# A change to a kernel

A Trainium2 kernel in Tile for eight cores. Each change is traced through the code before it is run; then its result is given, and at the end why.

## The inputs

From the reference program:

~~~python
kernel_name = 'mk_decoder_preln_d1_seqx_r4_ddf99a'
~~~

The reference program's inputs, by name, type and shape, before any split over the cores:

~~~text
x: bfloat16 [16, 256, 256]
ctx_1024: bfloat16 [16, 256, 256]
L0_attn_w_qkv: bfloat16 [256, 768]
L0_attn_w_out: bfloat16 [256, 256]
L0_xattn_igate_kernel: bfloat16 [768, 4]
L0_xattn_igate_bias: bfloat16 [4]
L0_xattn_fgate_kernel: bfloat16 [768, 4]
L0_xattn_fgate_bias: bfloat16 [4]
L0_xattn_outnorm_scale: bfloat16 [256]
L0_ffn_centroids: bfloat16 [16, 256]
L0_ffn_expert_biases: bfloat16 [16]
L0_ffn_Wr: bfloat16 [16, 256, 256]
L0_ffn_br: bfloat16 [16, 256]
L0_ffn_Ws: bfloat16 [2, 256, 256]
L0_ffn_bs: bfloat16 [2, 256]
~~~

## The kernel

This version passes the check below. Parts that the changes do not touch are left out, as marked.

~~~python
import ml_dtypes
import numpy as np
import concourse.bass as bass
import concourse.tile as tile
from concourse import mybir
F32 = mybir.dt.float32
BF16 = mybir.dt.bfloat16
ALU = mybir.AluOpType
ACT = mybir.ActivationFunctionType
# ... lines 10 to 15 stand in the diff
        "x": (core, None, None),
        "ctx_1024": (core, None, None),
        "L0_ffn_Wr": (core, None, None),
    }
def _tables():
    inv = (1.0 / np.float32(10000.0) ** (np.arange(0, 16, 2, dtype=np.float32) / np.float32(16))).astype(np.float32)
    freqs = np.outer(np.arange(256, dtype=np.float32), inv).astype(np.float32)
    ct = np.repeat(np.cos(freqs), 2, axis=1)
    st = np.repeat(np.sin(freqs), 2, axis=1)
# ... lines 25 to 46 stand in the diff
    wqkv, wout = ins["L0_attn_w_qkv"], ins["L0_attn_w_out"]
    wig, big_, wfg, bfg = (ins["L0_xattn_igate_kernel"], ins["L0_xattn_igate_bias"], ins["L0_xattn_fgate_kernel"], ins["L0_xattn_fgate_bias"])
    osc = ins["L0_xattn_outnorm_scale"]
    cen, eb = ins["L0_ffn_centroids"], ins["L0_ffn_expert_biases"]
# ... lines 51 to 68 stand in the diff
        wq_sb = C.tile([P, 2, 768], BF16, name="wq_sb")
        nc.scalar.dma_start(out=wq_sb[:], in_=wqkv.rearrange("(c p) n -> p c n", p=P))
        ca = C.tile([P, 256], BF16, name="ca")
        nc.sync.dma_start(out=ca[:], in_=d_ca[:])
        S.preload_act_table_set("natural_log_exp_and_others")
        cst = C.tile([P, 256], F32, name="cst")
        nc.sync.dma_start(out=cst[:], in_=d_cs[:])
        nc.sync.dma_start(out=x_sb[:, 2:4, :], in_=xv[:, 2:4, :])
        wr_sb = C.tile([P, 2, 2, 256], BF16, name="wr_sb")
# ... lines 78 to 89 stand in the diff
        gbrow = C.tile([1, 8], BF16, name="gbrow")
        nc.sync.dma_start(out=gbrow[:, 0:4], in_=bfg.rearrange("(o h) -> o h", o=1))
        nc.sync.dma_start(out=gbrow[:, 4:8], in_=big_.rearrange("(o h) -> o h", o=1))
        osc_row = C.tile([1, 256], BF16, name="osc_row")
        nc.sync.dma_start(out=osc_row[:], in_=osc.rearrange("(o d) -> o d", o=1))
        ws_sb = C.tile([P, 2, 2, 256], BF16, name="ws_sb")
        nc.sync.dma_start(out=ws_sb[:], in_=Ws.rearrange("e (c p) d -> p e c d", p=P))
# ... lines 97 to 102 left out
        bss = C.tile([2, 256], BF16, name="bss")
        nc.sync.dma_start(out=bss[:], in_=bs[:, :])
# ... lines 105 to 112 stand in the diff
        V.memset(one_c[:], 1.0)
        ones_row = C.tile([1, 256], BF16, name="ones_row")
# ... lines 115 to 131 stand in the diff
            G.memset(g4[:].rearrange("p b c -> p (b c)").bitcast(F32), 0.0)
            g4s.append(g4)
        m2f = []
        for t in range(4):
            m = C.tile([P, 8], F32, name=f"m2f{t}")
            G.memset(m[:], 3.0e38)
            m2f.append(m)
        def rstd_of(src_tiles, n, tag):
            mv = W.tile([P, n, 2], F32, name=f"mv{tag}", tag=f"mv{tag}")
            for i, s in enumerate(src_tiles):
                st = W.tile([P, 6], F32, name="bnst", tag="bnst", bufs=4)
# ... lines 143 to 145 left out
            S.activation(out=ln[:], in_=mv[:, :, 1], func=ACT.Ln, bias=eps[:])
            rs = W.tile([P, n], F32, name=f"rs{tag}", tag=f"rs{tag}")
            S.activation(out=rs[:], in_=ln[:], func=ACT.Exp, scale=-0.5)
            return mv, rs
        wrt_my = C.tile([P, 2, 2, 256], BF16, name="wrt_my")
        wrt = C.tile([P, 8, 1024], BF16, name="wrt")
        def wprep():
            for e in range(2):
                pt = tr_tile([P, 2, 256])
# ... lines 155 to 161 stand in the diff
                    wrt[:], wrt_my[:].rearrange("p e c o -> p (e c o)"), remote_sem=recv, repeat="R p f -> S p R f"
                )
                cc.wait_inc(recv, inc, acquire=[wrt[:]])
        wpad = C.tile([P, 2, 32, 32], BF16, name="wpad")
        wqh = wq_sb[:, :, 0:512].rearrange("p c (h d) -> p c h d", d=16)
        def pad_weights(hs, copy):
            copy(out=wpad[:, :, hs, 0:16], in_=wqh[:, :, hs, :])
            for r in range(2):
                copy(out=wpad[:, :, hs, 16 + r : 32 : 2], in_=wqh[:, :, hs, 1 - r : 16 : 2])
        xnT = C.tile([P, 2, 512], BF16, name="xnT")
        kT = C.tile([P, 4, 512], BF16, name="kT")
        qT1 = C.tile([P, 4, 512], BF16, name="qT1")
        x1 = C.tile([P, 4, 256], F32, name="x1")
        x2 = C.tile([P, 4, 256], F32, name="x2")
        oscb = C.tile([P, 256], BF16, name="oscb")
        ctxT = C.tile([P, 2, 512], BF16, name="ctxT")
        wsT = C.tile([P, 2, 256], BF16, name="wsT")
        cenT = C.tile([P, 2, 16], BF16, name="cenT")
        wg8 = C.tile([P, 4, 8], BF16, name="wg8")
        def front_ln(b):
            Ts = (2 * b, 2 * b + 1)
            mv, rs = rstd_of([x_sb[:, t, :] for t in Ts], 2, "a")
            pt = tr_tile([P, 2, 256])
            for i, t in enumerate(Ts):
                xn = W.tile([P, 256], BF16, name="xn", tag="xn", bufs=2)
                V.tensor_scalar(out=xn[:], in0=x_sb[:, t, :], scalar1=mv[:, i, 0:1], scalar2=rs[:, i : i + 1], op0=ALU.subtract, op1=ALU.mult)
                for c in range(2):
                    T.transpose(pt[:, c, i * 128 : i * 128 + 128], xn[:, c * 128 : c * 128 + 128], ident)
            S.copy(out=xnT[:, :, b * 256 : b * 256 + 256], in_=pt[:])
        def front_qkv(b):
            Ts = (2 * b, 2 * b + 1)
# ... lines 193 to 221 stand in the diff
            V.memset(mneg[:].rearrange("p a b c -> p (a b c)").bitcast(F32), 0.0)
            for g in range(4):
                for jp in range(2):
                    ps = sc_tile()
                    for jj in range(2):
                        j = 2 * jp + jj
                        r = slice(32 * j, 32 * j + 32)
                        T.matmul(ps[:, jj, 0:128], lhsT=qT1[r, g, o : o + 128], rhs=kT[r, g, o : o + 128], start=True, stop=False, skip_group_check=True)
                        T.matmul(ps[:, jj, 128:384], lhsT=qT1[r, g, o + 128 : o + 256], rhs=kT[r, g, o : o + 256], start=False, stop=False, skip_group_check=True)
                    for jj in range(2):
                        dst = ps[:, jj, 0:512].rearrange("p (a m) -> p a m", a=2)[:, :, 0:128]
                        T.matmul(dst, lhsT=ident, rhs=mnat2, start=False, stop=True, skip_group_check=True)
                    h = 4 * g + 2 * jp
                    V.tensor_reduce(out=mneg[:, 0, 0, h : h + 2], in_=ps[:, :, 0:128], axis=AX.X, op=ALU.max, negate=True)
                    V.tensor_reduce(out=mneg[:, 1, 0, h : h + 2], in_=ps[:, :, 128:384], axis=AX.X, op=ALU.max, negate=True)
            V.tensor_copy(out=mneg[:, :, 1:4, 0:16], in_=mneg[:, :, 0:1, 0:16].to_broadcast([P, 2, 3, 16]))
            pt = tr_tile([P, 256])
            for i in range(2):
                T.transpose(pt[:, i * 128 : i * 128 + 128], mneg[:, i].rearrange("p a c -> p (a c)"), ident)
# ... lines 241 to 299 stand in the diff
            V.tensor_reduce(out=mx[:, 0:1], in_=rr, axis=AX.X, op=ALU.max)
            V.tensor_reduce(out=mx[:, 1:2], in_=rr, axis=AX.X, op=ALU.min)
            pm = tr_tile([1, 2, 128])
            for k in range(2):
                T.transpose(pm[:, k, :], mx[:, k : k + 1], ident)
            m2 = W.tile([1, 2], F32, name="m2", tag="m2")
            V.tensor_reduce(out=m2[:, 0:1], in_=pm[:, 0, :], axis=AX.X, op=ALU.max)
            V.tensor_reduce(out=m2[:, 1:2], in_=pm[:, 1, :], axis=AX.X, op=ALU.min)
            lo = W.tile([1, 1], F32, name="lo", tag="lo")
            V.tensor_scalar(out=lo[:], in0=m2[:, 1:2], scalar1=1e-25, scalar2=None, op0=ALU.is_lt)
# ... lines 310 to 343 stand in the diff
            V.tensor_copy(out=cenT[:], in_=pt[:])
        qTs = [C.tile([P, 2, 256], BF16, name=f"mq{b}") for b in range(2)]
        def mlstm_q(b):
            Ts = (2 * b, 2 * b + 1)
            mv, rs = rstd_of([x1[:, t, :] for t in Ts], 2, "b")
            pt = tr_tile([P, 2, 256])
            for i, t in enumerate(Ts):
                xn = W.tile([P, 256], BF16, name="xn", tag="xn", bufs=2)
                V.tensor_scalar(out=xn[:], in0=x1[:, t, :], scalar1=mv[:, i, 0:1], scalar2=rs[:, i : i + 1], op0=ALU.subtract, op1=ALU.mult)
# ... lines 353 to 442 stand in the diff
            V.tensor_tensor(out=ss[:], in0=ss[:], in1=r[:], op=ALU.mult)
            V.tensor_tensor(out=ss[:], in0=ss[:], in1=r[:], op=ALU.mult)
            S.activation(out=ss[:], in_=ss[:], func=ACT.Ln, scale=1.0 / 64, bias=eps[:])
# ... lines 446 to 455 stand in the diff
        osb = C.tile([P, 4, 256], BF16, name="osb")
        oall = C.tile([P, 4, 8, 256], BF16, name="oall")
        def moe(t):
            mv, rs = rstd_of([x2[:, t, :]], 1, "c")
            ub = W.tile([P, 256], BF16, name="ub", tag="ub")
            V.tensor_scalar(out=ub[:], in0=x2[:, t, :], scalar1=mv[:, 0, 0:1], scalar2=rs[:], op0=ALU.subtract, op1=ALU.mult)
            s1 = W.tile([P, 2], F32, name="s1", tag="s1")
            G.tensor_scalar(out=s1[:, 0:1], in0=rs[:], scalar1=1.0, scalar2=None, op0=ALU.add)
            G.tensor_tensor(out=s1[:, 1:2], in0=rs[:], in1=mv[:, 0, 0:1], op=ALU.mult)
            xu = W.tile([P, 256], F32, name="xu", tag="xu")
            G.tensor_scalar(out=xu[:], in0=x2[:, t, :], scalar1=s1[:, 0:1], scalar2=s1[:, 1:2], op0=ALU.mult, op1=ALU.subtract)
            pt = tr_tile([P, 2, 128])
# ... lines 468 to 476 left out
            sc = W.tile([P, 16], F32, name="scr", tag="scr")
# ... lines 478 to 495 left out
            po = mm_tile([P, 256])
# ... lines 497 to 500 left out
            for k in range(2):
# ... lines 502 to 516 left out
                for e8 in range(8):
                    e_ = 8 * k + e8
                    for c in range(2):
                        off = (e_ % 2) * 512 + c * 256
                        T.matmul(po[:], lhsT=gu[:, e8, c, :], rhs=wrt[:, e_ // 2, off : off + 256], start=False, stop=e_ == 15 and c == 1)
            V.tensor_tensor(out=osb[:, t, :], in0=po[:], in1=xu[:], op=ALU.add)
        def gather(t):
            with tc.collective(replica_groups=[list(range(8))], shared_outs=[oall[:, t]], sems=1) as cc:
                (recv,) = cc.sems
                inc = cc.remote_dma_broadcast_einops(oall[:, t], osb[:, t, :], remote_sem=recv, repeat="R p f -> S p R f")
                cc.wait_inc(recv, inc, acquire=[oall[:, t]])
            b, i = divmod(t, 2)
            ov = out.rearrange("(r b) (t p) d -> t b p r d", b=2, p=P)
            nc.sync.dma_start(out=ov[i, b], in_=oall[:, t])
# ... lines 531 to 557 stand in the diff
~~~

## The check

Each version is built for the chip and then run in the instruction-level simulator with its race detector on. The run must end, and the outputs must be finite and agree with the reference within bounds. A version can fail by a data race, a semaphore race, a deadlock, NaN or inf, wrong values, a read of memory that it has not written, or a refusal by the build. The simulator fills memory that was never written with NaN and refuses most reads of bytes that still belong to an earlier tile. Tile gives a tile its slot at its first write; tiles of one tag take their slots in the order in which the code first writes them, while other ready work may be reordered; a deadlock over slots is found when the kernel is built.

## Change 1, to the kernel above

~~~diff
--- before.py
+++ after.py
@@ -10,6 +10,7 @@
 AX = mybir.AxisListType
 P = 128
 BIG = 1.0e30
+NWARM = 10
 def input_shard_spec():
     core = ("core_a", "core_b", "hbm")
     return {
@@ -25,22 +26,20 @@
     st[:, 0::2] *= -1.0
     cs = np.tile(np.concatenate([ct.T, st.T], axis=0), (4, 1))
     i = np.arange(128)
-    nid = np.zeros((128, 4), np.float32)
-    nid[:4] = -np.eye(4)
     ntri = np.where(i[:, None] <= i[None, :], -1.0, 0.0)
-    ff = np.concatenate([ntri, -np.ones((128, 128)), nid], axis=1).astype(np.float32)
+    nid = -np.eye(8, dtype=np.float32)
     ident = np.eye(128, dtype=np.float32)
     perm = ((i[:, None] // 32 == i[None, :] // 32) & (i[:, None] % 16 == i[None, :] % 16)).astype(np.float32)
     mnat = np.where(i[None, :] <= i[:, None], 0.0, -BIG)
     mtr = np.where(i[None, :] >= i[:, None], 0.0, -BIG)
-    hcol = np.zeros((128, 4), np.float32)
-    for h in range(4):
+    hcol = np.zeros((128, 8), np.float32)
+    for h in range(8):
         for j in range(2):
             hcol[32 * j + h, h] = 1.0
     cenb = ident - (i[:, None] // 64 == i[None, :] // 64) / 64.0
     ca = np.concatenate([ident, perm], axis=1).astype(ml_dtypes.bfloat16)
-    cb = np.concatenate([mnat, mnat, mtr, mtr, cenb, hcol], axis=1).astype(ml_dtypes.bfloat16)
-    return cs.astype(np.float32), ff, ca, cb
+    cb = np.concatenate([mnat, mnat, mtr, mtr, cenb, ntri, -np.ones((128, 128)), hcol], axis=1).astype(ml_dtypes.bfloat16)
+    return cs.astype(np.float32), nid, ca, cb
 def kernel(tc, ins, outs):
     nc = tc.nc
     x, ctx = ins["x"], ins["ctx_1024"]
@@ -51,18 +50,19 @@
     Wr, br, Ws, bs = ins["L0_ffn_Wr"], ins["L0_ffn_br"], ins["L0_ffn_Ws"], ins["L0_ffn_bs"]
     out = outs[0]
     V, S, G, T = nc.vector, nc.scalar, nc.gpsimd, nc.tensor
-    cs_np, ff_np, ca_np, cb_np = _tables()
+    cs_np, nid_np, ca_np, cb_np = _tables()
     d_cs = nc.inline_tensor(cs_np, name="c_cs")
-    d_ff = nc.inline_tensor(ff_np, name="c_ff")
+    d_nid = nc.inline_tensor(nid_np, name="c_nid")
     d_ca = nc.inline_tensor(ca_np, name="c_ca")
     d_cb = nc.inline_tensor(cb_np, name="c_cb")
     with tc.sbuf_pool(name="cst", bufs=1) as C, tc.sbuf_pool(name="wk", bufs=2) as W, tc.psum_pool(name="ps", bufs=2) as PS:
         def sc_tile(shape=(P, 2, 512)):
             return PS.tile(list(shape), F32, name="sc", tag="sc", bufs=2)
+        one_bank = ["g", 4]
         def tr_tile(shape, dt=BF16):
-            return PS.tile(shape, dt, name="tr", tag="g", bufs=4)
+            return PS.tile(shape, dt, name="tr", tag=one_bank[0], bufs=one_bank[1])
         def mm_tile(shape):
-            return PS.tile(shape, F32, name="mm", tag="g", bufs=4)
+            return PS.tile(shape, F32, name="mm", tag=one_bank[0], bufs=one_bank[1])
         x_sb = C.tile([P, 4, 256], BF16, name="x_sb")
         xv = x.rearrange("b (t p) d -> p (b t) d", p=P)
         nc.sync.dma_start(out=x_sb[:, 0:2, :], in_=xv[:, 0:2, :])
@@ -78,12 +78,12 @@
         nc.sync.dma_start(out=wr_sb[:], in_=Wr.rearrange("e (c p) d -> p e c d", p=P))
         ctx_sb = C.tile([P, 4, 256], BF16, name="ctx_sb")
         nc.sync.dma_start(out=ctx_sb[:], in_=ctx.rearrange("b (t p) d -> p (b t) d", p=P))
-        cb = C.tile([P, 644], BF16, name="cb")
+        cb = C.tile([P, 904], BF16, name="cb")
         nc.sync.dma_start(out=cb[:], in_=d_cb[:])
         wo_sb = C.tile([P, 2, 256], BF16, name="wo_sb")
         nc.sync.dma_start(out=wo_sb[:], in_=wout.rearrange("(c p) n -> p c n", p=P))
-        ff = C.tile([P, 260], F32, name="ff")
-        nc.sync.dma_start(out=ff[:], in_=d_ff[:])
+        nid8 = C.tile([8, 8], F32, name="nid8")
+        nc.sync.dma_start(out=nid8[:], in_=d_nid[:])
         wg_sb = C.tile([P, 6, 2, 4], BF16, name="wg_sb")
         nc.sync.dma_start(out=wg_sb[:, :, 0, :], in_=wfg.rearrange("(c p) n -> p c n", p=P))
         nc.sync.dma_start(out=wg_sb[:, :, 1, :], in_=wig.rearrange("(c p) n -> p c n", p=P))
@@ -105,8 +105,8 @@
         ident, perm = ca[:, 0:128], ca[:, 128:256]
         mnat2 = cb[:, 0:256].rearrange("p (a m) -> p a m", a=2)
         mtr2 = cb[:, 256:512].rearrange("p (a m) -> p a m", a=2)
-        cenb, hcol = cb[:, 512:640], cb[:, 640:644]
-        ntri, nones, nid4 = ff[:, 0:128], ff[:, 128:256], ff[0:4, 256:260]
+        cenb, hcol = cb[:, 512:640], cb[:, 896:904]
+        ntri2, ntri, nones = cb[:, 640:896], cb[:, 640:768], cb[:, 768:896]
         eps = C.tile([P, 1], F32, name="eps")
         V.memset(eps[:], 1e-5)
         one_c = C.tile([P, 1], F32, name="one_c")
@@ -115,17 +115,28 @@
         G.memset(ones_row[:], 1.0)
         half_row = C.tile([2, 128], BF16, name="half_row")
         G.memset(half_row[:], 0.5)
-        onesf = C.tile([4, 256], F32, name="onesf")
+        onesf = C.tile([8, 256], F32, name="onesf")
         G.memset(onesf[:], 1.0)
         vaug = C.tile([P, 4, 16, 17], BF16, name="vaug")
         G.memset(vaug[:, :, :, 16:17], 1.0)
-        vc = C.tile([P, 4, 4, 65], BF16, name="vc")
-        G.memset(vc[:, :, :, 64:65], 1.0)
-        mrow = []
-        for b in range(2):
-            mr = C.tile([P, 256], BF16, name=f"mrow{b}")
-            G.memset(mr[:].bitcast(F32), 0.0)
-            mrow.append(mr)
+        vc = C.tile([P, 4, 4, 64], BF16, name="vc")
+        ones_col = C.tile([P, 1], BF16, name="ones_col")
+        V.memset(ones_col[:], 1.0)
+        mr = C.tile([P, 256], BF16, name="mr")
+        G.memset(mr[:].bitcast(F32), 0.0)
+        lfh = C.tile([P, 2, 20], BF16, name="lfh")
+        G.memset(lfh[:].rearrange("p a b -> p (a b)").bitcast(F32), 0.0)
+        lfl = C.tile([P, 2, 20], BF16, name="lfl")
+        G.memset(lfl[:].rearrange("p a b -> p (a b)").bitcast(F32), 0.0)
+        wgi = C.tile([P, 4, 2, 8], BF16, name="wgi")
+        G.memset(wgi[:].rearrange("p a b c -> p (a b c)").bitcast(F32), 0.0)
+        gbi = C.tile([1, 2, 8], BF16, name="gbi")
+        G.memset(gbi[:].rearrange("p a b -> p (a b)").bitcast(F32), 0.0)
+        junk = C.tile([P, 512], BF16, name="junk")
+        V.memset(junk[:].bitcast(F32), 0.0)
+        pw = mm_tile([P, 512])
+        for k in range(NWARM):
+            T.matmul(pw[:], lhsT=junk[:, 0:128], rhs=junk[:], start=True, stop=True)
         g4s, ngs = [], []
         for t in range(4):
             g4 = C.tile([P, 4, 32], BF16, name=f"g4{t}")
@@ -155,7 +166,7 @@
                 for dc in range(2):
                     for oc in range(2):
                         T.transpose(pt[:, dc, oc * 128 : oc * 128 + 128], wr_sb[:, e, oc, dc * 128 : dc * 128 + 128], ident)
-                S.copy(out=wrt_my[:, e, :, :], in_=pt[:])
+                V.tensor_copy(out=wrt_my[:, e, :, :], in_=pt[:])
             with tc.collective(replica_groups=[list(range(8))], shared_outs=[wrt[:]], sems=1) as cc:
                 (recv,) = cc.sems
                 inc = cc.remote_dma_broadcast_einops(
@@ -193,29 +204,32 @@
             o = b * 256
             qcs = W.tile([P, 4, 256], BF16, name="qcs", tag="qcs")
             csb = cst[:].unsqueeze(1).to_broadcast([P, 2, 256])
-            for hb, dst in ((16, kT[:, :, o : o + 256]), (0, qcs[:])):
-                pp = sc_tile((P, 4, 256))
-                for g2 in range(2):
-                    for g in (2 * g2, 2 * g2 + 1):
+            for g2 in range(2):
+                gs = slice(2 * g2, 2 * g2 + 2)
+                for hb, dst in ((0, qcs[:, gs, :]), (16, kT[:, gs, o : o + 256])):
+                    pp = mm_tile([P, 2, 256])
+                    for k in range(2):
+                        h0 = hb + 8 * g2 + 4 * k
                         for c in range(2):
                             T.matmul(
-                                pp[:, g, :],
-                                lhsT=wpad[:, c, hb + 4 * g : hb + 4 * g + 4, :].rearrange("p h d -> p (h d)"),
+                                pp[:, k, :],
+                                lhsT=wpad[:, c, h0 : h0 + 4, :].rearrange("p h d -> p (h d)"),
                                 rhs=xnT[:, c, o : o + 256],
                                 start=c == 0,
                                 stop=c == 1,
                             )
-                    V.tensor_tensor(out=dst[:, 2 * g2 : 2 * g2 + 2, :], in0=pp[:, 2 * g2 : 2 * g2 + 2, :], in1=csb, op=ALU.mult)
+                    V.tensor_tensor(out=dst, in0=pp[:], in1=csb, op=ALU.mult)
             for g2 in range(2):
                 pr = mm_tile([P, 2, 256])
                 for k in range(2):
                     T.matmul(pr[:, k, :], lhsT=perm, rhs=qcs[:, 2 * g2 + k, :], start=True, stop=True)
                 S.copy(out=qT1[:, 2 * g2 : 2 * g2 + 2, o : o + 256], in_=pr[:])
-            pv = mm_tile([P, 2, 256])
-            for i, t in enumerate(Ts):
-                for c in range(2):
-                    T.matmul(pv[:, i, :], lhsT=xnT[:, c, t * 128 : t * 128 + 128], rhs=wq_sb[:, c, 512:768], start=c == 0, stop=c == 1)
-            S.copy(out=vaug[:, Ts[0] : Ts[0] + 2, :, 0:16], in_=pv[:].rearrange("p i (h d) -> p i h d", d=16))
+                if g2 == 0:
+                    pv = mm_tile([P, 2, 256])
+                    for i, t in enumerate(Ts):
+                        for c in range(2):
+                            T.matmul(pv[:, i, :], lhsT=xnT[:, c, t * 128 : t * 128 + 128], rhs=wq_sb[:, c, 512:768], start=c == 0, stop=c == 1)
+                    S.copy(out=vaug[:, Ts[0] : Ts[0] + 2, :, 0:16], in_=pv[:].rearrange("p i (h d) -> p i h d", d=16))
         def true_max(b):
             o = b * 256
             mneg = W.tile([P, 2, 4, 32], BF16, name="mneg", tag="mneg", bufs=1)
@@ -241,59 +255,77 @@
             mT = W.tile([P, 256], BF16, name="mT", tag="mT", bufs=1)
             V.tensor_copy(out=mT[:], in_=pt[:])
             return mT
-        def attn_group(b, g, oacc, mT):
+        def scores(b, s_, mT=None):
+            o = b * 256
+            g, jp = divmod(s_, 2)
+            ps = sc_tile()
+            for jj in range(2):
+                j = 2 * jp + jj
+                h = 4 * g + j
+                r = slice(32 * j, 32 * j + 32)
+                last = mT is None
+                kw = {} if last else {"skip_group_check": True}
+                T.matmul(ps[:, jj, 0:256], lhsT=kT[r, g, o : o + 128], rhs=qT1[r, g, o : o + 256], start=True, stop=last, **kw)
+                T.matmul(ps[:, jj, 256:384], lhsT=kT[r, g, o + 128 : o + 256], rhs=qT1[r, g, o + 128 : o + 256], start=last, stop=last, **kw)
+                if not last:
+                    one_h = ident[r, 32 * j + h : 32 * j + h + 1].to_broadcast([32, 128])
+                    T.matmul(ps[:, jj, 0:256], lhsT=one_h, rhs=mT[r, :], start=False, stop=False, skip_group_check=True)
+                    T.matmul(ps[:, jj, 256:384], lhsT=one_h, rhs=mT[r, 128:256], start=False, stop=True, skip_group_check=True)
+            return ps
+        def probs(ps):
+            pT = W.tile([P, 2, 512], BF16, name="pT", tag="pT", bufs=4)
+            S.activation(out=pT[:, :, 0:384], in_=ps[:, :, 0:384], func=ACT.Exp, scale=0.25)
+            dg = pT[:].rearrange("p j (a m) -> p j a m", a=2)[:, :, :, 0:128]
+            G.affine_select(out=dg, in_=dg, pattern=[[0, 2], [0, 2], [1, 128]], compare_op=ALU.is_ge, fill=0.0, base=0, channel_multiplier=-1)
+            return pT
+        ria = [C.tile([P, 2, 16], F32, name=f"ria{b}") for b in range(2)]
+        oaccs, ons = {}, {}
+        def pv_step(b, s_, pT):
             t0, t1_ = 2 * b, 2 * b + 1
-            o = b * 256
-            pss = []
-            for jp in range(2):
-                ps = sc_tile()
-                for jj in range(2):
-                    j = 2 * jp + jj
-                    h = 4 * g + j
-                    r = slice(32 * j, 32 * j + 32)
-                    last = mT is None
-                    kw = {} if last else {"skip_group_check": True}
-                    T.matmul(ps[:, jj, 0:256], lhsT=kT[r, g, o : o + 128], rhs=qT1[r, g, o : o + 256], start=True, stop=last, **kw)
-                    T.matmul(ps[:, jj, 256:384], lhsT=kT[r, g, o + 128 : o + 256], rhs=qT1[r, g, o + 128 : o + 256], start=last, stop=last, **kw)
-                    if not last:
-                        one_h = ident[r, 32 * j + h : 32 * j + h + 1].to_broadcast([32, 128])
-                        T.matmul(ps[:, jj, 0:256], lhsT=one_h, rhs=mT[r, :], start=False, stop=False, skip_group_check=True)
-                        T.matmul(ps[:, jj, 256:384], lhsT=one_h, rhs=mT[r, 128:256], start=False, stop=True, skip_group_check=True)
-                pss.append(ps)
-            for jp in range(2):
-                ps = pss[jp]
-                pT = W.tile([P, 2, 512], BF16, name="pT", tag="pT", bufs=4)
-                S.activation(out=pT[:, :, 0:384], in_=ps[:, :, 0:384], func=ACT.Exp, scale=0.25)
-                dg = pT[:].rearrange("p j (a m) -> p j a m", a=2)[:, :, :, 0:128]
-                G.affine_select(out=dg, in_=dg, pattern=[[0, 2], [0, 2], [1, 128]], compare_op=ALU.is_ge, fill=0.0, base=0, channel_multiplier=-1)
-                for jj in range(2):
-                    h = 4 * g + 2 * jp + jj
-                    hh = h % 8
-                    T.matmul(oacc[:, 0, hh, :], lhsT=pT[:, jj, 0:128], rhs=vaug[:, t0, h, :], start=True, stop=True)
-                    T.matmul(oacc[:, 1, hh, :], lhsT=pT[:, jj, 128:256], rhs=vaug[:, t0, h, :], start=True, stop=False)
-                    T.matmul(oacc[:, 1, hh, :], lhsT=pT[:, jj, 256:384], rhs=vaug[:, t1_, h, :], start=False, stop=True)
-        ria = [C.tile([P, 2, 16], F32, name=f"ria{b}") for b in range(2)]
-        def attn(b, mT=None):
-            Ts = (2 * b, 2 * b + 1)
-            on = W.tile([P, 2, 16, 16], BF16, name="on", tag="on")
-            for half in range(2):
-                oacc = mm_tile([P, 2, 8, 17])
-                for gg in range(2):
-                    attn_group(b, 2 * half + gg, oacc, mT)
+            if s_ % 4 == 0:
+                oaccs[b] = mm_tile([P, 2, 8, 17])
+            if s_ == 0:
+                ons[b] = W.tile([P, 2, 16, 16], BF16, name="on", tag="on")
+            oacc = oaccs[b]
+            for jj in range(2):
+                h = 2 * s_ + jj
+                hh = h % 8
+                T.matmul(oacc[:, 0, hh, :], lhsT=pT[:, jj, 0:128], rhs=vaug[:, t0, h, :], start=True, stop=True)
+                T.matmul(oacc[:, 1, hh, :], lhsT=pT[:, jj, 128:256], rhs=vaug[:, t0, h, :], start=True, stop=False)
+                T.matmul(oacc[:, 1, hh, :], lhsT=pT[:, jj, 256:384], rhs=vaug[:, t1_, h, :], start=False, stop=True)
+            if s_ % 4 == 3:
+                half = s_ // 4
                 hs = slice(8 * half, 8 * half + 8)
                 ri = ria[b][:, :, hs]
                 V.reciprocal(out=ri, in_=oacc[:, :, :, 16])
-                V.tensor_tensor(out=on[:, :, hs, :], in0=oacc[:, :, :, 0:16], in1=ri.unsqueeze(3).to_broadcast([P, 2, 8, 16]), op=ALU.mult)
-            for i, t in enumerate(Ts):
-                pt = tr_tile([P, 2, 128])
-                for c in range(2):
-                    T.transpose(pt[:, c, :], on[:, i, 8 * c : 8 * c + 8, :].rearrange("p h d -> p (h d)"), ident)
-                oT = W.tile([P, 2, 128], BF16, name="oT", tag="oT")
-                S.copy(out=oT[:], in_=pt[:])
-                pa = mm_tile([P, 256])
-                for c in range(2):
-                    T.matmul(pa[:], lhsT=oT[:, c, :], rhs=wo_sb[:, c, :], start=c == 0, stop=c == 1)
-                V.tensor_tensor(out=x1[:, t, :], in0=pa[:], in1=x_sb[:, t, :], op=ALU.add)
+                V.tensor_tensor(out=ons[b][:, :, hs, :], in0=oacc[:, :, :, 0:16], in1=ri.unsqueeze(3).to_broadcast([P, 2, 8, 16]), op=ALU.mult)
+        oTs = {}
+        def out_tr(b, i):
+            t = 2 * b + i
+            pt = tr_tile([P, 2, 128])
+            for c in range(2):
+                T.transpose(pt[:, c, :], ons[b][:, i, 8 * c : 8 * c + 8, :].rearrange("p h d -> p (h d)"), ident)
+            oTs[t] = W.tile([P, 2, 128], BF16, name="oT", tag="oT", bufs=4)
+            if b == 0:
+                V.tensor_copy(out=oTs[t][:], in_=pt[:])
+            else:
+                S.copy(out=oTs[t][:], in_=pt[:])
+        def out_proj(b, i):
+            t = 2 * b + i
+            pa = mm_tile([P, 256])
+            for c in range(2):
+                T.matmul(pa[:], lhsT=oTs[t][:, c, :], rhs=wo_sb[:, c, :], start=c == 0, stop=c == 1)
+            V.tensor_tensor(out=x1[:, t, :], in0=pa[:], in1=x_sb[:, t, :], op=ALU.add)
+        def redo(b):
+            one_bank[:] = ["sc", 2]
+            mT = true_max(b)
+            for s_ in range(8):
+                pv_step(b, s_, probs(scores(b, s_, mT)))
+            for i in range(2):
+                out_tr(b, i)
+                out_proj(b, i)
+            mlstm_q(b)
+            one_bank[:] = ["g", 4]
         def unsafe_flag(b):
             mx = W.tile([P, 2], BF16, name="mx", tag="mx")
             rr = ria[b][:].rearrange("p a h -> p (a h)")
@@ -310,34 +342,37 @@
             fl = W.tile([1, 1], mybir.dt.int32, name="fl", tag="fl")
             V.scalar_tensor_tensor(out=fl[:], in0=m2[:, 0:1], scalar=1e15, in1=lo[:], op0=ALU.is_gt, op1=ALU.max)
             return fl
-        def prep_a():
-            for b in range(2):
-                pt = tr_tile([P, 2, 256])
-                for i in range(2):
-                    for c in range(2):
-                        T.transpose(pt[:, c, i * 128 : i * 128 + 128], ctx_sb[:, 2 * b + i, c * 128 : c * 128 + 128], ident)
-                S.copy(out=ctxT[:, :, b * 256 : b * 256 + 256], in_=pt[:])
+        def prep_ctxT(b):
+            pt = tr_tile([P, 2, 256])
+            for i in range(2):
+                for c in range(2):
+                    T.transpose(pt[:, c, i * 128 : i * 128 + 128], ctx_sb[:, 2 * b + i, c * 128 : c * 128 + 128], ident)
+            V.tensor_copy(out=ctxT[:, :, b * 256 : b * 256 + 256], in_=pt[:])
+        def prep_vc(b):
+            pv = mm_tile([P, 2, 256])
+            for i in range(2):
+                for c in range(2):
+                    tk = slice((2 * b + i) * 128, (2 * b + i) * 128 + 128)
+                    T.matmul(pv[:, i, c * 128 : c * 128 + 128], lhsT=ctxT[:, c, tk], rhs=cenb, start=True, stop=True)
+            V.tensor_copy(out=vc[:, 2 * b : 2 * b + 2, :, :], in_=pv[:].rearrange("p i (h d) -> p i h d", d=64))
+        def prep_gw():
             wgv = wg_sb[:].rearrange("p c g h -> p c (g h)")
             G.tensor_scalar(out=wg8[:, 0:2], in0=wgv[:, 0:2], scalar1=8.0, scalar2=None, op0=ALU.mult)
             G.tensor_tensor(out=wg8[:, 2:4], in0=wgv[:, 2:4], in1=wgv[:, 4:6], op=ALU.add)
             for b in range(2):
-                pv = mm_tile([P, 2, 256])
-                for i in range(2):
-                    for c in range(2):
-                        tk = slice((2 * b + i) * 128, (2 * b + i) * 128 + 128)
-                        T.matmul(pv[:, i, c * 128 : c * 128 + 128], lhsT=ctxT[:, c, tk], rhs=cenb, start=True, stop=True)
-                S.copy(out=vc[:, 2 * b : 2 * b + 2, :, 0:64], in_=pv[:].rearrange("p i (h d) -> p i h d", d=64))
+                G.tensor_copy(out=wgi[:, :, b, 4 * b : 4 * b + 4], in_=wg8[:, :, 4:8])
+                G.tensor_copy(out=gbi[:, b, 4 * b : 4 * b + 4], in_=gbrow[:, 4:8])
+            G.tensor_tensor(out=wsm[:], in0=ws_sb[:, 0], in1=ws_sb[:, 1], op=ALU.add)
+        wsm = C.tile([P, 2, 256], BF16, name="wsm")
         def prep_b():
             po = mm_tile([P, 256])
             T.matmul(po[:], lhsT=ones_row[:, 0:128], rhs=osc_row[:], start=True, stop=True)
-            S.copy(out=oscb[:], in_=po[:])
-            wsm = W.tile([P, 2, 256], BF16, name="wsm", tag="wsm", bufs=1)
-            G.tensor_tensor(out=wsm[:], in0=ws_sb[:, 0], in1=ws_sb[:, 1], op=ALU.add)
+            V.tensor_copy(out=oscb[:], in_=po[:])
             pt = tr_tile([P, 2, 256])
             for dc in range(2):
                 for oc in range(2):
                     T.transpose(pt[:, dc, oc * 128 : oc * 128 + 128], wsm[:, oc, dc * 128 : dc * 128 + 128], ident)
-            S.mul(out=wsT[:], in_=pt[:], mul=0.5)
+            V.tensor_scalar(out=wsT[:], in0=pt[:], scalar1=0.5, scalar2=None, op0=ALU.mult)
             pt = tr_tile([P, 2, 16])
             for c in range(2):
                 T.transpose(pt[:, c, :], cen_sb[:, c * 128 : c * 128 + 128], ident[0:16, 0:16])
@@ -353,90 +388,120 @@
                 for c in range(2):
                     T.transpose(pt[:, c, i * 128 : i * 128 + 128], xn[:, c * 128 : c * 128 + 128], ident)
             S.mul(out=qTs[b][:], in_=pt[:], mul=0.125)
+        gt = {}
+        def gates_ctx():
+            gt["pf"] = mm_tile([P, 4, 8])
+            gt["prow"] = mm_tile([8, 256])
+            pf, prow = gt["pf"], gt["prow"]
+            for t in range(4):
+                T.matmul(pf[:, t, :], lhsT=ones_row[:, 0:128], rhs=gbrow[:], start=t == 0, stop=False, skip_group_check=True)
+                for c in range(2):
+                    T.matmul(pf[:, t, :], lhsT=ctxT[:, c, t * 128 : t * 128 + 128], rhs=wg8[:, 2 + c, :], start=False, stop=False, skip_group_check=True)
+            for b in range(2):
+                T.matmul(prow[:], lhsT=gbi[:, b, :], rhs=ones_row[:], start=b == 0, stop=False, skip_group_check=True)
+                for c in range(2):
+                    T.matmul(prow[:], lhsT=wgi[:, 2 + c, b, :], rhs=ctxT[:, c, b * 256 : b * 256 + 256], start=False, stop=False, skip_group_check=True)
+        def gates():
+            pf, prow = gt["pf"], gt["prow"]
+            for t in range(4):
+                b, i = divmod(t, 2)
+                for c in range(2):
+                    T.matmul(pf[:, t, :], lhsT=qTs[b][:, c, i * 128 : i * 128 + 128], rhs=wg8[:, c, :], start=False, stop=c == 1, skip_group_check=True)
+            for b in range(2):
+                for c in range(2):
+                    T.matmul(prow[:], lhsT=wgi[:, c, b, :], rhs=qTs[b][:, c, :], start=False, stop=False, skip_group_check=True)
+            lf = W.tile([P, 4, 4], F32, name="lf", tag="lf", bufs=1)
+            ex = W.tile([P, 4, 4], F32, name="ex", tag="ex", bufs=1)
+            fp = pf[:, :, 0:4]
+            S.activation(out=ex[:], in_=fp, func=ACT.Abs)
+            S.activation(out=ex[:], in_=ex[:], func=ACT.Exp, scale=-1.0)
+            S.activation(out=ex[:], in_=ex[:], func=ACT.Ln, bias=one_c[:])
+            V.scalar_tensor_tensor(out=lf[:], in0=fp, scalar=0.0, in1=ex[:], op0=ALU.min, op1=ALU.subtract)
+            def padded(tl):
+                return tl[:, :, 0:16].rearrange("p b (i h) -> p b i h", i=2)[:, :, :, 0:4]
+            lfv = lf[:].rearrange("p (b i) h -> p b i h", b=2)
+            V.tensor_copy(out=padded(lfh), in_=lfv)
+            V.tensor_tensor(out=padded(lfl), in0=lfv, in1=padded(lfh), op=ALU.subtract)
+            for tl in (lfh, lfl):
+                fl = tl[:].rearrange("p a b -> p (a b)")
+                for b in range(2):
+                    T.matmul(prow[:], lhsT=fl[:, 16 * b : 16 * b + 8], rhs=ntri2, start=False, stop=False, skip_group_check=True)
+                    T.matmul(prow[:, 128:256], lhsT=fl[:, 16 * b + 8 : 16 * b + 16], rhs=ntri, start=False, stop=tl is lfl and b == 1, skip_group_check=True)
+            M = W.tile([8, 256], F32, name="M", tag="M", bufs=1)
+            V.tensor_tensor_scan(out=M[:], data0=onesf[:], data1=prow[:], initial=-3.0e38, op0=ALU.mult, op1=ALU.max)
+            pcs = mm_tile([P, 2, 2, 8])
+            def cs_mm(dst, i, first, last):
+                todo = [(ntri, 0)] if i == 0 else [(nones, 0), (ntri, 1)]
+                todo = [(w, padded(tl)[:, :, ii, :]) for tl in (lfh, lfl) for w, ii in todo]
+                for k, (w, rhs) in enumerate(todo):
+                    T.matmul(dst, lhsT=w, rhs=rhs, start=first and k == 0, stop=last and k == len(todo) - 1, skip_group_check=True)
+            for i in range(2):
+                cs_mm(pcs[:, 0, i, :], i, True, True)
+            for i in range(2):
+                cs_mm(pcs[:, 1, i, :], i, True, False)
+                T.matmul(pcs[:, 1, i, :], lhsT=M[:, i * 128 : i * 128 + 128], rhs=nid8[:], start=False, stop=True, skip_group_check=True)
+            V.tensor_scalar(out=mr[0:8], in0=M[:], scalar1=-1.0, scalar2=None, op0=ALU.mult)
+            V.scalar_tensor_tensor(out=mr[32:40], in0=M[:], scalar=-1.0, in1=mr[0:8], op0=ALU.mult, op1=ALU.subtract)
+            ai = W.tile([P, 4, 4], F32, name="ai", tag="ai", bufs=1)
+            V.tensor_copy(out=ai[:], in_=pf[:, :, 4:8])
+            at = W.tile([P, 2, 8], F32, name="at", tag="at", bufs=1)
+            V.tensor_tensor(
+                out=at[:].rearrange("p i (b h) -> p i b h", b=2),
+                in0=ai[:].rearrange("p (b i) h -> p i b h", b=2),
+                in1=pcs[:, 0].rearrange("p i (b h) -> p i b h", b=2),
+                op=ALU.add,
+            )
+            et = W.tile([P, 2, 8], F32, name="et", tag="et", bufs=1)
+            S.activation(out=et[:], in_=pcs[:, 1], func=ACT.Exp)
+            gt["at"], gt["et"] = at, et
         def mlstm(b):
             Ts = (2 * b, 2 * b + 1)
             o = b * 256
             qT = qTs[b]
-            mr = mrow[b]
-            pf = mm_tile([P, 2, 8])
-            prow = mm_tile([4, 256])
-            for i, t in enumerate(Ts):
-                for c in range(2):
-                    T.matmul(pf[:, i, :], lhsT=ctxT[:, c, t * 128 : t * 128 + 128], rhs=wg8[:, 2 + c, :], start=c == 0, stop=False)
-                for c in range(2):
-                    T.matmul(pf[:, i, :], lhsT=qT[:, c, i * 128 : i * 128 + 128], rhs=wg8[:, c, :], start=False, stop=False)
-                T.matmul(pf[:, i, :], lhsT=ones_row[:, 0:128], rhs=gbrow[:], start=False, stop=True)
-            for c in range(2):
-                T.matmul(prow[:], lhsT=wg8[:, 2 + c, 4:8], rhs=ctxT[:, c, o : o + 256], start=c == 0, stop=False, skip_group_check=True)
-            for c in range(2):
-                T.matmul(prow[:], lhsT=wg8[:, c, 4:8], rhs=qT[:, c, :], start=False, stop=False, skip_group_check=True)
-            T.matmul(prow[:], lhsT=gbrow[:, 4:8], rhs=ones_row[:], start=False, stop=False, skip_group_check=True)
-            lf = W.tile([P, 2, 4], F32, name="lf", tag="lf")
-            ex = W.tile([P, 2, 4], F32, name="ex", tag="ex")
-            fp = pf[:, :, 0:4]
-            V.tensor_scalar(out=lf[:], in0=fp, scalar1=-1.0, scalar2=None, op0=ALU.mult)
-            V.tensor_tensor(out=ex[:], in0=lf[:], in1=fp, op=ALU.min)
-            S.activation(out=ex[:], in_=ex[:], func=ACT.Exp)
-            S.activation(out=ex[:], in_=ex[:], func=ACT.Ln, bias=one_c[:])
-            V.scalar_tensor_tensor(out=lf[:], in0=fp, scalar=0.0, in1=ex[:], op0=ALU.min, op1=ALU.subtract)
-            T.matmul(prow[:], lhsT=lf[:, 0, :], rhs=ff[:, 0:256], start=False, stop=False, skip_group_check=True)
-            T.matmul(prow[:, 128:256], lhsT=lf[:, 1, :], rhs=ntri, start=False, stop=True, skip_group_check=True)
-            pcs = mm_tile([P, 2, 2, 4])
-            T.matmul(pcs[:, 0, 0, :], lhsT=ntri, rhs=lf[:, 0, :], start=True, stop=True)
-            T.matmul(pcs[:, 0, 1, :], lhsT=nones, rhs=lf[:, 0, :], start=True, stop=False)
-            T.matmul(pcs[:, 0, 1, :], lhsT=ntri, rhs=lf[:, 1, :], start=False, stop=True)
-            M = W.tile([4, 256], F32, name="M", tag="M")
-            V.tensor_tensor_scan(out=M[:], data0=onesf[:], data1=prow[:], initial=-3.0e38, op0=ALU.mult, op1=ALU.max)
-            V.tensor_scalar(out=mr[0:4], in0=M[:], scalar1=-1.0, scalar2=None, op0=ALU.mult)
-            V.scalar_tensor_tensor(out=mr[32:36], in0=M[:], scalar=-1.0, in1=mr[0:4], op0=ALU.mult, op1=ALU.subtract)
-            ai = W.tile([P, 2, 4], F32, name="ai", tag="ai")
-            V.tensor_copy(out=ai[:], in_=pf[:, :, 4:8])
-            at = W.tile([P, 2, 4], F32, name="at", tag="at")
-            V.tensor_tensor(out=at[:], in0=ai[:], in1=pcs[:, 0], op=ALU.add)
-            T.matmul(pcs[:, 1, 0, :], lhsT=ntri, rhs=lf[:, 0, :], start=True, stop=False)
-            T.matmul(pcs[:, 1, 0, :], lhsT=M[:, 0:128], rhs=nid4, start=False, stop=True)
-            T.matmul(pcs[:, 1, 1, :], lhsT=nones, rhs=lf[:, 0, :], start=True, stop=False)
-            T.matmul(pcs[:, 1, 1, :], lhsT=ntri, rhs=lf[:, 1, :], start=False, stop=False)
-            T.matmul(pcs[:, 1, 1, :], lhsT=M[:, 128:256], rhs=nid4, start=False, stop=True)
-            et = W.tile([P, 2, 4], F32, name="et", tag="et")
-            S.activation(out=et[:], in_=pcs[:, 1], func=ACT.Exp)
+            at, et = gt["at"], gt["et"]
+            cv = mm_tile([P, 2, 4, 64])
+            if b == 0:
+                gt["dn"] = mm_tile([P, 2, 2, 4])
+            dn = gt["dn"][:, b]
+            def decay(h):
+                hb = 4 * b + h
+                pp = sc_tile()
+                T.matmul(pp[:, 0, 0:256], lhsT=hcol[:, hb : hb + 1].to_broadcast([P, 128]), rhs=mr[:], start=True, stop=False, skip_group_check=True)
+                T.matmul(pp[:, 0, 256:384], lhsT=hcol[:, hb : hb + 1].to_broadcast([P, 128]), rhs=mr[:, 128:256], start=False, stop=False, skip_group_check=True)
+                dst = pp[:, 0, 0:512].rearrange("p (a m) -> p a m", a=2)[:, :, 0:128]
+                T.matmul(dst, lhsT=ident, rhs=mtr2, start=False, stop=True, skip_group_check=True)
+                r = slice(64 * (h % 2), 64 * (h % 2) + 64)
+                hp = h // 2
+                T.matmul(pp[:, 1, 0:256], lhsT=ctxT[r, hp, o : o + 128], rhs=qT[r, hp, :], start=True, stop=True)
+                T.matmul(pp[:, 1, 256:384], lhsT=ctxT[r, hp, o + 128 : o + 256], rhs=qT[r, hp, 128:256], start=True, stop=True)
+                D = W.tile([P, 384], BF16, name="D", tag="D", bufs=3)
+                S.activation(out=D[:, 0:256], in_=pp[:, 0, 0:256], func=ACT.Exp, bias=at[:, 0, hb : hb + 1])
+                S.activation(out=D[:, 256:384], in_=pp[:, 0, 256:384], func=ACT.Exp, bias=at[:, 1, hb : hb + 1])
+                cm = W.tile([P, 384], BF16, name="cm", tag="cm", bufs=3)
+                V.tensor_tensor(out=cm[:], in0=pp[:, 1, 0:384], in1=D[:], op=ALU.mult)
+                return cm
+            def values(h, cm):
+                T.matmul(cv[:, 0, h, :], lhsT=cm[:, 0:128], rhs=vc[:, Ts[0], h, :], start=True, stop=True)
+                T.matmul(dn[:, 0, h : h + 1], lhsT=cm[:, 0:128], rhs=ones_col[:], start=True, stop=True)
+                T.matmul(cv[:, 1, h, :], lhsT=cm[:, 128:256], rhs=vc[:, Ts[0], h, :], start=True, stop=False)
+                T.matmul(cv[:, 1, h, :], lhsT=cm[:, 256:384], rhs=vc[:, Ts[1], h, :], start=False, stop=True)
+                T.matmul(dn[:, 1, h : h + 1], lhsT=cm[:, 128:256], rhs=ones_col[:], start=True, stop=False)
+                T.matmul(dn[:, 1, h : h + 1], lhsT=cm[:, 256:384], rhs=ones_col[:], start=False, stop=True)
+            yield
+            cms = []
+            for h in range(4):
+                cms.append(decay(h))
+                if h > 0:
+                    values(h - 1, cms[h - 1])
+                yield
+            values(3, cms[3])
+            sq = W.tile([P, 2, 4, 64], F32, name="sq", tag="sq")
+            S.activation(out=sq[:], in_=cv[:], func=ACT.Square)
+            ss = W.tile([P, 2, 4], F32, name="ss", tag="ss")
+            V.tensor_reduce(out=ss[:], in_=sq[:], axis=AX.X, op=ALU.add)
             den = W.tile([P, 2, 4], F32, name="den", tag="den")
-            ss = W.tile([P, 2, 4], F32, name="ss", tag="ss")
-            sq = W.tile([P, 2, 4, 64], F32, name="sq", tag="sq")
-            cvs = []
-            for hp in range(2):
-                h2 = slice(2 * hp, 2 * hp + 2)
-                pk = sc_tile()
-                for hh in range(2):
-                    r = slice(64 * hh, 64 * hh + 64)
-                    T.matmul(pk[:, hh, 0:256], lhsT=ctxT[r, hp, o : o + 128], rhs=qT[r, hp, :], start=True, stop=True)
-                    T.matmul(pk[:, hh, 256:384], lhsT=ctxT[r, hp, o + 128 : o + 256], rhs=qT[r, hp, 128:256], start=True, stop=True)
-                pd = sc_tile()
-                for hh in range(2):
-                    h = 2 * hp + hh
-                    T.matmul(pd[:, hh, 0:256], lhsT=hcol[:, h : h + 1].to_broadcast([P, 128]), rhs=mr[:], start=True, stop=False, skip_group_check=True)
-                    T.matmul(pd[:, hh, 256:384], lhsT=hcol[:, h : h + 1].to_broadcast([P, 128]), rhs=mr[:, 128:256], start=False, stop=False, skip_group_check=True)
-                    dst = pd[:, hh, 0:512].rearrange("p (a m) -> p a m", a=2)[:, :, 0:128]
-                    T.matmul(dst, lhsT=ident, rhs=mtr2, start=False, stop=True, skip_group_check=True)
-                D = W.tile([P, 2, 384], BF16, name="D", tag="D")
-                for hh in range(2):
-                    h = 2 * hp + hh
-                    S.activation(out=D[:, hh, 0:256], in_=pd[:, hh, 0:256], func=ACT.Exp, bias=at[:, 0, h : h + 1])
-                    S.activation(out=D[:, hh, 256:384], in_=pd[:, hh, 256:384], func=ACT.Exp, bias=at[:, 1, h : h + 1])
-                cm = W.tile([P, 2, 384], BF16, name="cm", tag="cm")
-                V.tensor_tensor(out=cm[:], in0=pk[:, :, 0:384], in1=D[:], op=ALU.mult)
-                cv = mm_tile([P, 2, 2, 65])
-                cvs.append(cv)
-                for hh in range(2):
-                    h = 2 * hp + hh
-                    T.matmul(cv[:, 0, hh, :], lhsT=cm[:, hh, 0:128], rhs=vc[:, Ts[0], h, :], start=True, stop=True)
-                    T.matmul(cv[:, 1, hh, :], lhsT=cm[:, hh, 128:256], rhs=vc[:, Ts[0], h, :], start=True, stop=False)
-                    T.matmul(cv[:, 1, hh, :], lhsT=cm[:, hh, 256:384], rhs=vc[:, Ts[1], h, :], start=False, stop=True)
-                S.activation(out=sq[:, :, h2, :], in_=cv[:, :, :, 0:64], func=ACT.Square)
-                dv = den[:, :, h2]
-                V.scalar_tensor_tensor(out=dv, in0=cv[:, :, :, 64], scalar=-1.0, in1=et[:, :, h2], op0=ALU.mult, op1=ALU.max)
-                V.tensor_tensor(out=dv, in0=dv, in1=cv[:, :, :, 64], op=ALU.max)
-                V.tensor_reduce(out=ss[:, :, h2], in_=sq[:, :, h2, :], axis=AX.X, op=ALU.add)
+            V.scalar_tensor_tensor(out=den[:], in0=dn, scalar=-1.0, in1=et[:, :, 4 * b : 4 * b + 4], op0=ALU.mult, op1=ALU.max)
+            V.tensor_tensor(out=den[:], in0=den[:], in1=dn, op=ALU.max)
             V.tensor_scalar(out=den[:], in0=den[:], scalar1=1e-6, scalar2=None, op0=ALU.add)
             r = W.tile([P, 2, 4], F32, name="r", tag="r")
             V.reciprocal(out=r[:], in_=den[:])
@@ -446,10 +511,8 @@
             S.activation(out=ss[:], in_=ss[:], func=ACT.Exp, scale=-0.5)
             V.tensor_tensor(out=r[:], in0=r[:], in1=ss[:], op=ALU.mult)
             nm = W.tile([P, 2, 4, 64], BF16, name="nm", tag="nm")
-            for hp in range(2):
-                h2 = slice(2 * hp, 2 * hp + 2)
-                V.tensor_tensor(out=nm[:, :, h2, :], in0=cvs[hp][:, :, :, 0:64], in1=r[:, :, h2].unsqueeze(3).to_broadcast([P, 2, 2, 64]), op=ALU.mult)
             for i, t in enumerate(Ts):
+                V.tensor_tensor(out=nm[:, i], in0=cv[:, i], in1=r[:, i].unsqueeze(2).to_broadcast([P, 4, 64]), op=ALU.mult)
                 nv = nm[:, i].rearrange("p h d -> p (h d)")
                 V.tensor_tensor(out=nv, in0=nv, in1=oscb[:], op=ALU.mult)
                 V.tensor_tensor(out=x2[:, t, :], in0=nv, in1=x1[:, t, :], op=ALU.add)
@@ -531,27 +594,54 @@
         def redo_if_unsafe(b, fl):
             flag = nc.values_load(fl[0:1, 0:1], skip_runtime_bounds_check_because="the flag is a comparison result, 0 or 1")
             with tc.If(flag != 0, preferred_fallthrough_block=False):
-                attn(b, true_max(b))
-                mlstm_q(b)
+                redo(b)
+        PEO = tc.manual_schedule(engines={mybir.EngineType.PE})
         front_ln(0)
+        pad_weights(slice(0, 16), V.tensor_copy)
         pad_weights(slice(16, 32), V.tensor_copy)
-        pad_weights(slice(0, 16), V.tensor_copy)
+        front_ln(1)
         front_qkv(0)
-        front_ln(1)
         front_qkv(1)
-        wprep()
-        prep_a()
-        attn(0)
-        fl0 = unsafe_flag(0)
-        mlstm_q(0)
-        attn(1)
-        prep_b()
-        redo_if_unsafe(0, fl0)
-        mlstm(0)
-        fl1 = unsafe_flag(1)
-        mlstm_q(1)
-        redo_if_unsafe(1, fl1)
-        mlstm(1)
+        prep_gw()
+        fls = {}
+        with PEO:
+            extra = {
+                1: [lambda: prep_ctxT(0)],
+                2: [lambda: prep_ctxT(1)],
+                3: [lambda: prep_vc(0)],
+                4: [lambda: prep_vc(1)],
+                5: [wprep],
+                7: [prep_b],
+                11: [lambda: out_tr(0, 0), lambda: out_tr(0, 1)],
+                12: [lambda: out_proj(0, 0), lambda: out_proj(0, 1)],
+                13: [lambda: fls.update({0: unsafe_flag(0)})],
+                15: [lambda: mlstm_q(0)],
+            }
+            steps = [(b, s_) for b in range(2) for s_ in range(8)]
+            pend = [scores(*steps[0]), scores(*steps[1])]
+            pTs = []
+            for k, st in enumerate(steps):
+                pTs.append(probs(pend[k]))
+                if k + 2 < 16:
+                    pend.append(scores(*steps[k + 2]))
+                if k > 0:
+                    pv_step(*steps[k - 1], pTs[k - 1])
+                for f in extra.get(k, ()):
+                    f()
+            pv_step(*steps[15], pTs[15])
+            out_tr(1, 0)
+            out_tr(1, 1)
+            out_proj(1, 0)
+            out_proj(1, 1)
+            fls[1] = unsafe_flag(1)
+            redo_if_unsafe(0, fls[0])
+            gates_ctx()
+            mlstm_q(1)
+            redo_if_unsafe(1, fls[1])
+            gates()
+            for b in range(2):
+                for _ in mlstm(b):
+                    pass
         for t in range(4):
             moe(t)
             gather(t)
~~~

### Trace

1. The hunks in order:
   - `NWARM`. Tables: `ntri`/`nones` move from F32 `ff` to BF16 `cb` (644 to 904 columns), `hcol` gets 8 columns, and `nid` becomes 8x8.
   - `one_bank` makes the tag of `tr_tile`/`mm_tile` switchable ("g",4 or "sc",2).
   - `onesf` has 8 rows; `vc` loses its 65th column; one `mr` replaces two. New are `ones_col`, `lfh`, `lfl`, `wgi`, `gbi`, `junk` and a warm-up tile `pw`.
   - Some evacuations move from S to V.
   - `front_qkv` uses one-bank tiles from "g".
   - Attention is split into `scores`, `probs`, `pv_step`, `out_tr`, `out_proj` and `redo`.
   - The prep functions are split; `wsm` moves to pool C.
   - Gates for both batches are merged; `mlstm` becomes a generator with one `sc` tile per head, plus `cv` and a shared `dn`.
   - The driver runs under `manual_schedule` for PE.

2. Constant columns: mnat 256, mtr 256, cenb 128, ntri 128, nones 128, hcol 8. The sum is 904, and `hcol` starts at 896. `ntri2 = cb[:, 640:896]` is ntri followed by -1s, so its right half subtracts the whole first tile. `nid8` is filled by its own DMA. The values -1 and 0 are exact in bf16.

3. Does a bf16 `lf` lose accuracy? `lfh` is the rounded value, `lfl` takes `lfv - padded(lfh)`, and both are multiplied and summed in F32 PSUM. About 16 bits remain, so the loss is small.

4. Padded indices: element (b,i,h) sits at 20b+8i+h. For b=0, columns 0:8 hold i0 in rows 0..3 and zeros in 4..7; columns 8:16 hold i1. For b=1, columns 16:24 are the four pad zeros 16..19, then 20..23, so rows 4..7 get b1,i0. Columns 24:32 are zeros, then 28..31 for b1,i1. The zeros come from the G memsets over 40 bf16, and `padded` never writes those columns. Each batch lands in its own four rows.

5. `wgi[:, :, b, 4b:4b+4]` takes `wg8[:, :, 4:8]`, the input gate half, after a memset of all 64 elements. `gbi` does likewise from `gbrow[:, 4:8]`. `gates_ctx` reads both after `prep_gw` writes them.

6. Accumulation bits. `pf` has `start` only at t=0's first matmul, which clears the whole bank by the Trainium skill's PSUM page. Each later t first finds clear bits in its own columns and overwrites, then adds. `prow` starts on the full 256 columns at b=0 and is never started again. Between `gates_ctx` and `gates` the tiles keep their banks, so no other start reaches them.

7. `pcs`: `pcs[:,0,0]` is complete before `pcs[:,0,1]` starts, and the clearing takes bits, not data. For `pcs[:,1,i]` the chain starts, then adds `M` times `nid8`, with no start between. `pcs[:,1,0]` finishes before `pcs[:,1,1]` starts.

8. `cv` and `dn` interleave in `values`, but in different banks. In `cv`, `[:,1,h]` starts and its second half follows directly; `dn[:,1,h]` likewise. When mlstm(1) starts in `dn`, batch 0's sums are complete, and their data stay. V reading `dn[:,0]` against PE writing `dn[:,1]` shares a bank, but Tile orders accesses to one bank of one tensor.

9. `decay`: `pp[:,0,0:256]` starts; 256:384 has clear bits and overwrites; the mask adds to 0:128 and 256:384. The products go to `pp[:,1,...]`, the other bank, both from the same row tile. `hcol` column hb picks rows hb and 32+hb of `mr`, which the two writes `mr[0:8]` and `mr[32:40]` fill; the rest is memset. `at[:, i, hb]` was laid out as p i (b h), matching.

10. Operands. `scalar_tensor_tensor` into `mr[32:40]` reads `M` and `mr[0:8]`, both from partition 0, so the input quadrants agree. `den` has one PSUM input per instruction. `Abs` on ScalarE is a filler function in every table set, by the skill's ScalarE page. GpSimd gets only SBUF tiles.

11. Does the matmul accept `dst` [P,8] with rhs `padded(tl)[:, :, ii, :]`, which is [P,2,4]? Eight elements stream either way, and the lower column is (b,h) in both. Whether the builder compares the shapes is not printed, and the Trainium skill does not say. This stays a small doubt about refusal.

12. PSUM space: "sc" 2 slots of 2 banks plus "g" 4 slots of 1 bank is 8. `pp` [P,2,256], `cv` [P,2,4,64] and `pw` are 2 KiB each. `one_bank` at ["sc",2] adds no tag.

13. Slots in the PE-ordered loop. Score tiles: `pend` holds 2, and scores(k+2) follows probs(k), which frees one. In "g", `oacc` opens at k=1 and closes at k=4; the extras at k=1,2,3 are one tile each. The second opens at k=5; wprep takes two, and `prep_b` at k=7 takes three while `oacc` is open until k=8. Would the fourth tile after `oacc` wait for it? Only under a fixed rotation; Tile allocates from a free pool, and the other three slots are freed by V copies that do not depend on `oacc`. For b=1 `oacc` opens at k=9 with two `out_tr` tiles at k=11; at k=12 pv_step(11) closes it before `out_proj`.

14. Tail slots: `pf`, `prow` open; `mlstm_q(1)` takes a third and frees it; `pcs` a third; then `cv`, `dn`. `cv` takes the fourth, and `dn` waits for `pf` or `prow`, whose last reads are `ai` and the scan. For b=1, `cv` finds free slots. No cycle.

15. `redo` on "sc" with 2 slots: s_=0 takes scores in one and `oacc` in the other. scores(1) reuses the first after its Exp. At s_=4 scores takes the freed slot, and the new `oacc` waits for V's read of the old one. `true_max` tiles are evacuated one after another, and `pt` after them. It never takes a "g" slot while `pf` and `prow` are open.

16. Other tags: a third `on` in `redo` takes the slot of a finished one; `oT` has 4. `ria[0]` is complete at k=8, before `unsafe_flag(0)` at k=13. mlstm_q(0) at k=15 follows `out_proj(0,...)` at k=12. `wsm` is assigned before any call runs.

17. `front_qkv`: h0 = hb+8*g2+4*k equals the former hb+4g with g=2*g2+k; `dst` covers the same two groups. `pad_weights` runs earlier for both halves. `pw` is written from memset `junk` and never read, which leaves only its slot to release.

18. Forecast: no certain fault was met. The riskiest new access is `prep_b`'s third "g" tile while `oacc` is open, closed by free-pool allocation and the V evacuations. The doubts left are the [P,2,4] operand and the runtime `If` inside the PE manual schedule. A pass is expected.

Verdict before the run: it passes the check (chance of passing: 73 in 100).

### Result

The version passed the check.

## Why change 1 passed

A near version deadlocked:

~~~text
concourse.bass_interp.DeadlockException: Deadlock detected!
Tile tr_1127 (needed by I-1051, BassTileConditionalBlock from kernel.py::593) is waiting for a slot of tag 'g' of pool 'ps' (bufs=4); only 2 of that tag's slots are held (by mm_1003, mm_1004), but this control-flow block can't start until as many are free as its body uses.
If the tiles on a line above must be live at the same time, raise bufs= for their tag or give some of them another tag.
Core 0, ins I-1322, InstMatmult from kernel.py::406 deadlocked waiting for instruction I-1051, BassTileConditionalBlock from kernel.py::593 to start in instruction I-1322
[cut]
~~~

From that version to this one:

~~~diff
--- before.py
+++ after.py
@@ -59,8 +59,9 @@
         def sc_tile(shape=(P, 2, 512)):
             return PS.tile(list(shape), F32, name="sc", tag="sc", bufs=2)
+        one_bank = ["g", 4]
         def tr_tile(shape, dt=BF16):
-            return PS.tile(shape, dt, name="tr", tag="g", bufs=4)
+            return PS.tile(shape, dt, name="tr", tag=one_bank[0], bufs=one_bank[1])
         def mm_tile(shape):
-            return PS.tile(shape, F32, name="mm", tag="g", bufs=4)
+            return PS.tile(shape, F32, name="mm", tag=one_bank[0], bufs=one_bank[1])
         x_sb = C.tile([P, 4, 256], BF16, name="x_sb")
         xv = x.rearrange("b (t p) d -> p (b t) d", p=P)
@@ -317,4 +318,5 @@
             V.tensor_tensor(out=x1[:, t, :], in0=pa[:], in1=x_sb[:, t, :], op=ALU.add)
         def redo(b):
+            one_bank[:] = ["sc", 2]
             mT = true_max(b)
             for s_ in range(8):
@@ -324,4 +326,5 @@
                 out_proj(b, i)
             mlstm_q(b)
+            one_bank[:] = ["g", 4]
         def unsafe_flag(b):
             mx = W.tile([P, 2], BF16, name="mx", tag="mx")
~~~

The place most likely to break is the second `redo_if_unsafe(1, fls[1])`. It stands between `gates_ctx()`, which first writes `pf` and `prow`, and `gates()`, whose matmuls and reads finish them. Both are `mm_tile`s of tag "g", so two of its four slots are held across the `tc.If`.

The near version let the body of `redo` draw its `tr_tile` and `mm_tile` tiles from "g" as well. Its message states the deciding rule: "this control-flow block can't start until as many are free as its body uses". Only two slots were held, by mm_1003 and mm_1004 (likely `pf` and `prow`), so the body needed more than the two left. Those two are released only after work behind the block: matmul I-1322 (likely in `gates`) waits for block I-1051. That closes the cycle.

Here `one_bank[:] = ["sc", 2]` at the head of `redo` moves every such tile, those of `true_max` and `mlstm_q` included, to "sc"; `one_bank[:] = ["g", 4]` puts the tag back. The block then asks for no "g" slot. No "sc" tile is open across it: the last score tile ends with the Exp in `probs`, and `decay` opens the next one later. Inside the body one `oacc` and one score tile fit the two slots.

On a chip. No chip run of this version is shown, and a pass in the simulator leaves that open.

The trace in hindsight. The forecast was right. Step 15 decided it: redo on "sc" needs two slots and "never takes a "g" slot while `pf` and `prow` are open". It did not state the rule that a conditional block waits for all its body's slots at once; it walked the slots one by one, as if in straight-line code, so the size of the risk was missed. Step 18 accordingly ranked `prep_b` as the riskiest place, not the second `If`. 

The result settles two open doubts: the build accepts the [P,2,4] operand of step 11, and the `If` within the PE manual schedule builds. Step 13 rested on free-pool allocation, which the pass supports.

To carry over. When a change keeps PSUM tiles open across a `tc.If`, count per tag the slots held there and those that the whole body takes for tiles it first writes, because the block starts only when all of the latter are free at once.
